# A change to a kernel

A Trainium2 kernel in raw Bass. Each change is traced through the code before it is run; then its result is given, and at the end why.

## The inputs

From the reference program:

~~~python
kernel_name = 'mk_xattn_seq_d4_seqx_r8_01e98c'
~~~

The reference program's inputs, by name, type and shape:

~~~text
x: float32 [16, 128, 256]
ctx_1024: float32 [16, 128, 128]
pos_1xS: int32 [1, 128]
mask_BxS_ik0: int32 [16, 128]
mask_BxS2_bk0: bool [16, 128]
L0_xattn_W_mem: float32 [256, 128]
L0_xattn_W_gate: float32 [256, 512]
L0_xattn_b_gate: float32 [256]
L0_xattn_norm_w: float32 [256]
L1_xattn_ln_in_w: float32 [256]
L1_xattn_ln_post_attn_w: float32 [256]
L1_xattn_ln_post_cross_w: float32 [256]
L1_xattn_v_qkv: float32 [256, 768]
L1_xattn_l_qkv: float32 [256, 768]
L1_xattn_v_dense: float32 [256, 256]
L1_xattn_l_dense: float32 [256, 256]
L1_xattn_cq_w: float32 [256, 128]
L1_xattn_ckv_w: float32 [128, 256]
L1_xattn_cdense_w: float32 [128, 256]
L1_xattn_v_gate: float32 [256, 688]
L1_xattn_v_up: float32 [256, 688]
L1_xattn_v_down: float32 [688, 256]
L1_xattn_l_gate: float32 [256, 688]
L1_xattn_l_up: float32 [256, 688]
L1_xattn_l_down: float32 [688, 256]
L2_xattn_ln_q_g: float32 [256]
L2_xattn_ln_q_b: float32 [256]
L2_xattn_Wq: float32 [256, 1024]
L2_xattn_Wkv: float32 [128, 2048]
L2_xattn_Wo: float32 [1024, 256]
L2_xattn_attn_gate: float32 [1]
L2_xattn_ln_ff_g: float32 [256]
L2_xattn_ln_ff_b: float32 [256]
L2_xattn_W1: float32 [256, 1024]
L2_xattn_W2: float32 [1024, 256]
L2_xattn_ff_gate: float32 [1]
L3_xattn_ln_q_g: float32 [256]
L3_xattn_ln_q_b: float32 [256]
L3_xattn_Wq: float32 [256, 1024]
L3_xattn_Wkv: float32 [128, 2048]
L3_xattn_Wo: float32 [1024, 256]
L3_xattn_attn_gate: float32 [1]
L3_xattn_ln_ff_g: float32 [256]
L3_xattn_ln_ff_b: float32 [256]
L3_xattn_W1: float32 [256, 1024]
L3_xattn_W2: float32 [1024, 256]
L3_xattn_ff_gate: float32 [1]
~~~

## The kernel

This version passes the check below. Parts that the changes do not touch are left out, as marked.

~~~python
from contextlib import ExitStack
import numpy as np
# ... lines 3 to 8 stand in the diff
ALU = mybir.AluOpType
ACT = mybir.ActivationFunctionType
AX_X = mybir.AxisListType.X
P = 128
B = 16
D = 256
DC = D // P
ROWS = 2
UNITS = 2
ITERS = B // (ROWS * UNITS)
TOK = ROWS * P
BANKS = 8
BANK = 512
HEADS = 16
# ... lines 23 to 27 left out
INNER = HEADS * HD2
IC = INNER // P
EXPERTS = 2
FF1 = 688
F1C = -(-FF1 // P)
FF2 = 1024
F2C = FF2 // P
# ... lines 35 to 38 left out
P_RING = 4
# ... lines 40 to 42 left out
def layout(parts):
    table, at = {}, 0
# ... lines 45 to 48 left out
W0, W0_COLS = layout([("mem", 1, D), ("gate", 2 * DC, D)])
W1A, W1A_COLS = layout([("qkv0", DC, 3 * D), ("qkv1", DC, 3 * D), ("dense0", DC, D), ("dense1", DC, D),
                        ("cq", DC, P), ("ckv", 1, 2 * P), ("cdense", 1, D)])
W1B, W1B_COLS = layout([("gate0", DC, F1C * P), ("up0", DC, F1C * P), ("gate1", DC, F1C * P),
                        ("up1", DC, F1C * P), ("down0", F1C, D), ("down1", F1C, D)])
# ... lines 54 to 60 stand in the diff
def here(*steps):
    return [(s, 0) for s in steps]
def ahead(*steps):
# ... lines 64 to 77 left out
def weave(slots, *sides):
    filled = [list(slot) for slot in slots]
    for steps, first, last in sides:
        n = last - first + 1
        for i, s in enumerate(steps):
            if s[0]:
                filled[first + i * n // len(steps)].append(s)
    return [s for slot in filled for s in slot]
def pre_memory(u):
    return [(k, u) for k in ("memT", "mem", "score0", "turn0", "mix0")]
def pre_self(u):
    return [("xvT", u), ("xlT", u), ("qk", u, 0), ("qk", u, 1), ("kT", u), ("v1", u), ("qT", u)] + spreads("self", u)
def spreads(kind, u):
    return [("spread", kind, u, b, half) for b in range(ROWS) for half in range(2)]
# ... lines 92 to 101 stand in the diff
        return [s for s in first[0:1] + second[0:1] + first[1:3] + second[1:2] + first[3:] + second[2:] if s[0]]
    return half(A_, here(*pre_memory(B_))) + half(B_, ahead(*norms) + ahead(*pre))
def steps_self(norms, pre):
# ... lines 105 to 108 left out
        for slot, steps in ((0, [("ck", u), ("cv", u), ("mask", u, 0), keys[0]]), (1, [keys[1], ("maskedT", u, 0)]),
                            (2, [("mask", u, 1)]), (3, [keys[2], ("maskedT", u, 1)]),
                            (4, [("dense", u), ("norm_cross", u)]), (5, [("scale", "cross", u), keys[3]]),
                            (6, [("nT", u)]), (7, [("cq", u)])):
# ... lines 113 to 121 left out
def steps_mlp1(norms, pre):
    def hidden(u):
        return [(k, u, e, j) for e in range(EXPERTS) for j in range(F1C // 2) for k in ("gate1", "up1")]
    h = len(hidden(A_))
    return weave([here(s) for s in hidden(A_) + hidden(B_) + [("down", A_), ("down", B_)]],
                 (here(*pre_mlp1(B_)), 0, h - 4),
                 (ahead(*norms), h, h + 2),
                 (ahead(*pre), 2 * h, 2 * h + 1),
                 (here(("end", A_)), 2 * h + 1, 2 * h + 1),
                 (here(("end", B_)), 2 * h + 1, 2 * h + 1))
def steps_attn2(norms, pre):
    def tail(u):
        return [("oT2", u, b, j) for b in range(ROWS) for j in range(2)] + [("wo", u), ("end", u)]
    n = ROWS * GROUPS
    return weave(attention([("media", A_), ("media", B_)]),
# ... lines 137 to 141 left out
def steps_ff2(norms, pre):
    def hidden(u):
        return [("w1", u, j) for j in range(F2C // 2)]
    h = F2C // 2
    return weave([here(s) for s in hidden(A_) + hidden(B_) + [("w2", A_), ("w2", B_)]],
                 (here(*pre_ff2(B_)), 0, 0),
                 (ahead(*norms), 1, h - 1),
                 (ahead(*pre), 2 * h - 1, 2 * h + 1),
                 (here(("end", A_), ("end", B_)), 2 * h + 1, 2 * h + 1))
PLAN = [(0, steps_memory, None, pre_memory), (1, steps_self, "self", pre_self),
        (1, steps_mlp1, "mlp", pre_mlp1), (2, steps_attn2, "q", pre_attn2),
        (2, steps_ff2, "ff", pre_ff2), (3, steps_attn2, "q", pre_attn2), (3, steps_ff2, "ff", pre_ff2)]
EVENTS = {
    "memT": "mm copied", "mem": "mm copied", "score0": "mm max exp", "turn0": "mm copied",
    "mix0": "mm rinv normed", "mixT": "mm copied", "gate0": "mm biased",
    "out0": "tanh gated fused stats aggr square mean eps rstd",
    "norm_self": "stats aggr square mean eps pow rstd", "norm_mlp": "stats aggr square mean eps pow rstd",
    "norm_cross": "stats aggr square mean eps rstd", "norm_q": "stats aggr eps rstd",
# ... lines 160 to 172 stand in the diff
        self.index = index
        self.layer, self.weave, norm, pre = PLAN[index]
        self.norms = [(f"norm_{norm}", u) for u in range(UNITS)] + [("scale", norm, u) for u in range(UNITS)] if norm else []
        self.pre = pre(A_)
        body = self.body = self.weave(self.norms, self.pre)
# ... lines 178 to 189 stand in the diff
        kind = step[0]
        before = PRIME.get((kind, event), 0) + self.base.get(kind, 0)
        return it * self.of_kind[kind] + (before + self.place[step] + 1)
    def earlier(self, step, n):
        same = sorted((s for s in self.place if s[0] == step[0]), key=self.place.get)
        at = self.place[step] - n
        return same[at % len(same)], -(at // len(same))
PHASES = []
for _i in range(len(PLAN)):
    PHASES.append(Phase(_i, PHASES[-1].after if PHASES else {}))
# ... lines 200 to 217 stand in the diff
                sems[kind, e] = ctx.enter_context(nc.semaphore(f"{kind}_{e}"))
        def sem(name):
            return ctx.enter_context(nc.semaphore(name))
        consts_in = sem("consts_in")
        weights_att = sem("weights_att")
        weights_ff = sem("weights_ff")
        x_in = [sem(f"x_in{u}") for u in range(UNITS)]
        xT_in = [sem(f"xT_in{u}") for u in range(UNITS)]
        ctx_in = [sem(f"ctx_in{u}") for u in range(UNITS)]
# ... lines 227 to 230 left out
        zeroed = sem("zeroed")
        primed = sem("primed")
# ... lines 233 to 247 stand in the diff
        rinv = sb("rinv", [P, 2, QUAD])
        rsum0 = sb("rsum0", [P, UNITS, ROWS])
# ... lines 250 to 264 left out
        vec = sb("vec", [P, DC * 11])
# ... lines 266 to 282 left out
        def qk_of(u, b):
            return o[u][:, b * BANK:(b + 1) * BANK]
# ... lines 285 to 290 stand in the diff
            w = head_width(kind) + 1
            at = ROWS * HEADS * (HD1 + 1) if kind == "cross" else 0
# ... lines 293 to 295 left out
        views = []
        for u in range(UNITS):
# ... lines 298 to 302 left out
            w.coT = h[:, 1792:2048]
            w.qT2 = h[:, 0:IC * TOK].rearrange("p (m t) -> p m t", m=IC)
# ... lines 305 to 310 stand in the diff
            w.k2 = kbd[u][:, :].rearrange("p (m b s t) -> p m b s t", m=IC, b=ROWS, s=2)
            w.x0 = o[u][:, 0:512].rearrange("p (b d) -> p b d", b=ROWS)
# ... lines 313 to 320 left out
        def out_of(kind, u, b, g):
            w = head_width(kind)
            at = {"self": b * D, "cross": 512 + b * P, "media": b * INNER}[kind] + (1024 if kind != "media" else 0)
            return o[u][:, at + g * QUAD * w:at + (g + 1) * QUAD * w].rearrange("p (h w) -> p h w", w=w)
        def rows(it, u):
            return bass.ds(it * (UNITS * ROWS) + u * ROWS, ROWS)
        def row(it, u, b):
# ... lines 328 to 333 stand in the diff
            return [s for s in ph.own if s[0] in LAST and s[1] == u][0]
        def run(eng, stages, ready=None):
# ... lines 336 to 350 left out
        ATT_LOADS = {1: 1, 3: 2, 5: 3}
        FF_LOADS = {0: 1, 2: 2, 4: 3, 6: 4}
# ... lines 353 to 355 left out
        def _(sp):
            for dst, src in ((rope_tab, "rope_tab"), (token, "token"), (pos_i, "pos"), (tt, "tt"), (media, "media"),
                             (gates, "gates"), (ident, "ident"), (causal, "causal"), (head_rows, "head_rows"),
                             (vec, "vec"), (rows0, "rows0")):
                sp.dma_start(dst[:, :] if len(dst.shape) == 2 else dst[:, :, :], dram[src]).then_inc(consts_in, 16)
            sp.dma_start(w_ff[:, 0:W0_COLS], dram["w0"]).then_inc(weights_ff, 16)
            sp.dma_start(w_att[:, 0:W1A_COLS], dram["w1a"]).then_inc(weights_att, 16)
            for (kind, event), n in PRIME.items():
                if n:
                    sp.sem_inc(sems[kind, event], n)
            sp.sem_inc(primed, 1)
            def load_ctx(ph, it, u, reader):
                wait(sp, ph, it, reader, "mm", back=1)
                sp.dma_start(ctxT[u][:, :].rearrange("p (b t) -> p b t", b=ROWS),
                             dram["ctxT"][:, rows(it, u), :]).then_inc(ctx_in[u], 16)
            def ended(ph):
                wait(sp, ph, ITERS - 1, ("end", B_), "done")
            for ph in PHASES:
                if ph.index == 0:
                    with sp.Fori(0, ITERS) as it:
                        for u in range(UNITS):
                            wait(sp, ph, it, ("gate0", u), "mm", back=1)
# ... lines 378 to 380 left out
                            wait(sp, ph, it, ("out0", u), "fused", back=1)
                            sp.dma_start(views[u].x0, dram["x"][:, rows(it, u), :]).then_inc(x_in[u], 16)
                if ph.index == 1:
                    for u in range(UNITS):
                        wait(sp, PHASES[0], ITERS - 1, ("mem", u), "mm")
                        load_ctx(ph, 0, u, ("cv", u))
                    ended(PHASES[0])
                    sp.dma_start(w_ff[:, 0:W1B_COLS], dram["w1b"]).then_inc(weights_ff, 16)
# ... lines 389 to 392 left out
                    sp.dma_start(w_att[:, 0:W2A_COLS], dram["w2a"]).then_inc(weights_att, 16)
                if ph.index in (3, 5):
                    reader = lambda u: ("v2", u, ROWS - 1, 1)
                    for u in range(UNITS):
                        before, last = (PHASES[1], ("cv", u)) if ph.index == 3 else (PHASES[3], reader(u))
                        wait(sp, before, ITERS - 1, last, "mm")
                        load_ctx(ph, 0, u, reader(u))
                    ended(PHASES[ph.index - 1])
                    sp.dma_start(w_ff[:, 0:W2B_COLS], dram["w2b" if ph.index == 3 else "w3b"])\
                      .then_inc(weights_ff, 16)
# ... lines 403 to 405 left out
                    if ph.index == 3:
                        ended(ph)
                        sp.dma_start(w_att[:, 0:W2A_COLS], dram["w3a"]).then_inc(weights_att, 16)
                if ph.index == 6:
                    with sp.Fori(0, ITERS) as it:
                        for u in range(UNITS):
                            wait(sp, ph, it, ("end", u), "done")
                            sp.dma_start(out[:, rows(it, u), :], x_all[:, rows(it, u), :]).then_inc(out_done, 16)
            sp.wait_ge(out_done, 16 * ITERS * UNITS)
        @block.tensor
# ... lines 416 to 421 stand in the diff
                bank = ps[dst_of]
                for i, src in enumerate(blocks):
# ... lines 424 to 432 left out
            def mem(ph, it, s, bank):
# ... lines 434 to 438 left out
            def score0(ph, it, s, bank):
# ... lines 440 to 442 left out
                wait(pe, ph, it, ("memT", u), "copied")
# ... lines 444 to 451 left out
            def mix0(ph, it, s, bank):
                u = s[1]
                wait(pe, ph, it, ("turn0", u), "copied")
                wait(pe, ph, it, ("mem", u), "copied")
# ... lines 456 to 462 left out
            def gate0(ph, it, s, bank):
                u = s[1]
                wg = weight(w_ff, W0, "gate")
                wait(pe, ph, it, ("mixT", u), "copied")
# ... lines 467 to 471 left out
            def expertT(ph, it, s, bank):
                u, e = s[1], 0 if s[0] == "xvT" else 1
                wait(pe, ph, it, ("scale", "self" if ph.index == 1 else "mlp", u), "xn")
                turn(s, ph.bank[s], [xn[u][:, b, e, c * P:(c + 1) * P] for c in range(DC) for b in range(ROWS)])
            def qk(ph, it, s, bank):
# ... lines 477 to 484 left out
            def v1(ph, it, s, bank):
# ... lines 486 to 492 left out
            def qkT(ph, it, s, bank):
                u, at = s[1], 0 if s[0] == "qT" else D
                wait(pe, ph, it, ("qk", u, ROWS - 1), "sum")
                turn(s, ph.bank[s], [qk_of(u, b)[:, at + c * P:at + (c + 1) * P] for b in range(ROWS) for c in range(DC)])
            def scores(ph, it, s, bank):
                kind, u, b, g = s[1:]
# ... lines 499 to 522 left out
            def values(ph, it, s, bank):
                kind, u, b, g = s[1:]
# ... lines 525 to 532 left out
            def maskedT(ph, it, s, bank):
# ... lines 534 to 536 left out
            def dense(ph, it, s, bank):
# ... lines 538 to 545 left out
            def nT(ph, it, s, bank):
                u = s[1]
                wait(pe, ph, it, ("scale", {1: "cross", 3: "q", 5: "q", 4: "ff", 6: "ff"}[ph.index], u), "xn")
                turn(s, ph.bank[s], [xn[u][:, b, 0, c * P:(c + 1) * P] for c in range(DC) for b in range(ROWS)])
            def cq(ph, it, s, bank):
                u = s[1]
                wait(pe, ph, it, ("nT", u), "copied")
# ... lines 553 to 555 left out
            def ctx_here(ph, it, u):
                pe.wait_ge(ctx_in[u], it * 16 + 16 * (CTX_BEFORE[ph.index] + 1))
            def ck(ph, it, s, bank):
# ... lines 559 to 561 left out
            def cv(ph, it, s, bank):
# ... lines 563 to 567 left out
            def coT(ph, it, s, bank):
                u = s[1]
                wait(pe, ph, it, ("values", "cross", u, ROWS - 1, GROUPS - 1), "normed")
                turn(s, ph.bank[s], [o[u][:, 1536 + b * P:1536 + (b + 1) * P] for b in range(ROWS)])
            def cdense(ph, it, s, bank):
                u = s[1]
                wait(pe, ph, it, ("coT", u), "copied")
# ... lines 575 to 578 left out
            def hidden1(ph, it, s, bank):
                u, e, j = s[1:]
                wait(pe, ph, it, ("xvT" if e == 0 else "xlT", u), "copied")
# ... lines 582 to 588 left out
            def down(ph, it, s, bank):
                u = s[1]
                wait(pe, ph, it, ("up1", u, EXPERTS - 1, F1C // 2 - 1), "h")
                for b in range(ROWS):
                    for e in range(EXPERTS):
                        for f in range(F1C):
                            t = mm(bank[:, b * D:(b + 1) * D], views[u].h1[:, e, f, b * P:(b + 1) * P],
                                   weight(w_ff, W1B, f"down{e}")[:, f, :], e + f == 0, e == 1 and f == F1C - 1)
# ... lines 597 to 608 stand in the diff
                if j == 0:
                    ctx_here(ph, it, u)
                for k in range(2):
# ... lines 612 to 615 left out
            def v2(ph, it, s, bank):
                u, b, j = s[1:]
                at = INNER + j * BANK
                done(mm(bank[:, :], ctxT[u][:, b * P:(b + 1) * P], weight(w_att, W2A, "kv")[:, 0, at:at + BANK],
                        True, True), s)
            def oT2(ph, it, s, bank):
                u, b, j = s[1:]
                wait(pe, ph, it, ("values", "media", u, b, GROUPS - 1), "normed")
# ... lines 624 to 655 stand in the diff
            pe.wait_ge(setup_v, 5)
            pe.matmul(ps[0][:, 0:2 * HD1], pos_hot, rope_tab[:], start=True, stop=True).then_inc(setup_pe, 1)
            pe.wait_ge(setup_v, VECTOR_SETUP)
            pe.wait_ge(primed, 1)
            holder = {}
            def job(ph, it, s):
                k = ph.bank[s]
                if k in holder:
# ... lines 664 to 666 left out
                    wait(pe, p, when, held, EMPTIED[held[0]])
# ... lines 668 to 671 left out
            def apart(ph, it, s):
                if s not in ph.bank:
                    return
                if s in ph.prologue and it == 0 and s == [t for t in ph.prologue if t in ph.bank][0]:
                    if ph.index in ATT_LOADS:
                        pe.wait_ge(weights_att, 16 * ATT_LOADS[ph.index])
                        pe.wait_ge(zeroed, 1 if ph.index == 1 else 2)
                    else:
                        pe.wait_ge(weights_ff, 16 * FF_LOADS[ph.index])
                job(ph, it, s)
            for ph in PHASES:
                for p, when, s in between(ph):
                    apart(p, when, s)
                for k, (p, when, s) in holder.items():
# ... lines 686 to 689 left out
                    wait(pe, p, when, s, EMPTIED[s[0]])
# ... lines 691 to 700 left out
        def _(dve):
            def done(ins, s, event):
                ins.then_inc(sems[s[0], event], 1)
            def copy(ph, it, s, dst, src):
                wait(dve, ph, it, s, "mm")
                done(dve.tensor_copy(dst, src), s, "copied")
            def mem(ph, it, s, bank):
# ... lines 708 to 721 left out
            def gate0(ph, it, s, bank):
# ... lines 723 to 725 left out
            def spread(ph, it, s, of):
# ... lines 727 to 736 left out
            def out0(ph, it, s, bank):
# ... lines 738 to 746 left out
                wait(dve, ph, it, s, "fused")
                spread(ph, it, s, lambda b: w.fused[:, b, :])
            def norm(ph, it, s, bank):
                u = s[1]
                if s[0] == "norm_cross":
                    wait(dve, ph, it, ("dense", u), "added")
                else:
                    wait(dve, PHASES[ph.index - 1], it, ("end", u), "done")
                spread(ph, it, s, lambda b: x_all[:, row(it, u, b), :])
            def scale(ph, it, s, bank):
                which, u = s[1:]
                wait(dve, ph, it, ("norm_" + which, u), "rstd")
                if which == "mlp":
                    wait(dve, ph, it, ("xlT", u), "mm", back=1)
# ... lines 761 to 767 stand in the diff
                        for e in range(EXPERTS):
                            t = dve.tensor_scalar(xn[u][:, b, e:e + 1, :], x_b, rstd[:, u, b, e:e + 1], None, ALU.mult)
# ... lines 770 to 775 left out
            def qk(ph, it, s, bank):
# ... lines 777 to 789 left out
            def scores(ph, it, s, bank):
# ... lines 791 to 795 left out
            def values(ph, it, s, bank):
                kind, u, b, g = s[1:]
# ... lines 798 to 806 left out
            def dense(ph, it, s, bank):
# ... lines 808 to 810 left out
                done(dve.tensor_tensor(x_u, bank[:, :].rearrange("p (b d) -> p b d", b=ROWS), x_u, ALU.add), s, "added")
            def up1(ph, it, s, bank):
                u, e, j = s[1:]
                wait(dve, ph, it, ("gate1", u, e, j), "silu")
# ... lines 815 to 817 left out
            def k2(ph, it, s, bank):
                u, j = s[1:]
                wait(dve, ph, it, s, "mm")
                for h in range(2):
                    part = slice(h * HD2, (h + 1) * HD2)
# ... lines 823 to 828 stand in the diff
                if ph.index == 0:
                    wait(dve, ph, it, ("out0", u), "rstd")
# ... lines 831 to 842 left out
                    t = dve.scalar_tensor_tensor(out=x_u, in0=r, scalar=tgates[:, n:n + 1], in1=x_u,
                                                 op0=ALU.mult, op1=ALU.add)
# ... lines 845 to 851 stand in the diff
            dve.tensor_scalar(pos_f[:, 1, :], pos_f[:, 0, :], 0.0, float(P), ALU.is_lt, ALU.mult).then_inc(setup_v, 1)
            dve.wait_ge(setup_v, 2)
# ... lines 854 to 877 left out
            def ready(ph):
                if ph.index in (1, 3):
                    dve.wait_ge(zeroed, 1 if ph.index == 1 else 2)
            run(dve, stages, ready)
        @block.scalar
        def _(act):
            def done(ins, s, event):
                ins.then_inc(sems[s[0], event], 1)
            def copy(ph, it, s, dst, src, scale=1.0, event="copied", func=ACT.Copy):
                wait(act, ph, it, s, "mm")
                done(act.activation(dst, src, func, scale=scale), s, event)
            def memT(ph, it, s, bank):
                copy(ph, it, s, views[s[1]].memT, bank[:, :].rearrange("p (c t) -> p c t", c=DC), D ** -0.5)
            def score0(ph, it, s, bank):
                u = s[1]
                wait(act, ph, it, s, "max")
                for b in range(ROWS):
                    t = act.activation(p_ring[u][:, b * P:(b + 1) * P], bank[:, b * P:(b + 1) * P], ACT.Exp,
                                       bias=nmax[:, u, b:b + 1], accum_out=rsum0[:, u, b:b + 1])
# ... lines 897 to 901 left out
            def out0(ph, it, s, bank):
                w = views[s[1]]
                wait(act, ph, it, ("gate0", s[1]), "biased")
                done(act.activation(w.z, w.z, ACT.Tanh, scale=0.5), s, "tanh")
            def expertT(ph, it, s, bank):
                u, e = s[1], 0 if s[0] == "xvT" else 1
                at = VEC["self_w" if ph.index == 1 else "mlp_w"]
                wait(act, ph, it, s, "mm")
                for c in range(DC):
                    t = act.activation(xT[u][:, e, c, :], bank[:, c * TOK:(c + 1) * TOK], ACT.Copy,
                                       scale=vec[:, at + c:at + c + 1])
                done(t, s, "copied")
            def v1(ph, it, s, bank):
                copy(ph, it, s, v_view("self", s[1])[:, :, :, 0:HD1],
                     bank[:, :].rearrange("p (b h d) -> p b h d", b=ROWS, h=HEADS))
            def qT(ph, it, s, bank):
                copy(ph, it, s, views[s[1]].qT1, bank[:, :].rearrange("p (b c t) -> p b c t", b=ROWS, c=DC), HD1 ** -0.5)
            def scores(ph, it, s, bank):
                i = ph.place[s]
                wait(act, ph, it, s, "max")
                before, back = ph.earlier(("turn",) + s[1:], P_RING)
                wait(act, ph, it, before, "copied", back)
                for j in range(QUAD):
                    part = slice(j * P, (j + 1) * P)
                    t = act.activation(p_ring[i % P_RING][:, part], bank[:, part], ACT.Exp,
                                       bias=nmax[:, i % P_RING, j:j + 1])
                done(t, s, "exp")
            def kT(ph, it, s, bank):
                wait(act, ph, it, spreads("self", s[1])[-1], "done", back=1)
                copy(ph, it, s, views[s[1]].k_flat, bank[:, :], event="flat")
            def ck(ph, it, s, bank):
                wait(act, ph, it, spreads("cross", s[1])[-1], "done", back=1)
                copy(ph, it, s, views[s[1]].ck_flat, bank[:, 0:TOK], event="flat")
            def maskedT(ph, it, s, bank):
                u, b = s[1:]
                copy(ph, it, s, views[u].oT1[:, b, :, :, :],
                     bank[:, :].rearrange("p (e c t) -> p e c t", e=EXPERTS, c=DC))
            def nT(ph, it, s, bank):
# ... lines 940 to 955 stand in the diff
                copy(ph, it, s, v_view("cross", s[1])[:, :, :, 0:HDC],
                     bank[:, 0:TOK].rearrange("p (b h d) -> p b h d", b=ROWS, h=HEADS))
            def coT(ph, it, s, bank):
                copy(ph, it, s, views[s[1]].coT, bank[:, 0:TOK])
            def gate1(ph, it, s, bank):
                before, back = ph.earlier(s, 2)
                wait(act, ph, it, ("up1",) + before[1:], "h", back)
                copy(ph, it, s, silu[ph.place[s] % 2], bank[:, :], event="silu", func=ACT.Silu)
            def q2(ph, it, s, bank):
# ... lines 965 to 967 left out
            def v2(ph, it, s, bank):
                u, b, j = s[1:]
                copy(ph, it, s, v_view("media", u)[:, b, j * 8:(j + 1) * 8, 0:HD2],
# ... lines 971 to 984 stand in the diff
            act.wait_ge(primed, 1)
            def ready(ph):
                if ph.index in (1, 3):
                    act.wait_ge(zeroed, 1 if ph.index == 1 else 2)
            run(act, stages, ready)
        @block.gpsimd
        def _(pool):
            def done(ins, s, event):
                ins.then_inc(sems[s[0], event], 1)
            def to_rstd(ph, it, s, bank):
# ... lines 995 to 1015 left out
            def qk(ph, it, s, bank):
                u, b = s[1:]
                wait(pool, ph, it, s, "halves")
                done(pool.tensor_tensor(qk_of(u, b), *rot_of(u, b), ALU.add), s, "sum")
            def mask(ph, it, s, bank):
                u, b = s[1:]
                wait(pool, ph, it, ("values", "self", u, b, GROUPS - 1), "normed")
# ... lines 1023 to 1026 left out
            def spread_keys(ph, it, s, bank):
                kind, u, b, half = s[1:]
                w = views[u]
                wait(pool, ph, it, ({"self": "kT", "cross": "ck"}[kind], u), "flat")
                if (b, half) == (0, 0):
                    other, back = ("cross", 1) if kind == "self" else ("self", 0)
                    wait(pool, ph, it, ("scores", other, u, ROWS - 1, GROUPS - 1), "exp", back)
                n = HEADS // 2
                if kind == "self":
                    src, rows_of = w.k_flat[:, (2 * b + half) * P:(2 * b + half + 1) * P], head_rows[:, 0:n]
                else:
# ... lines 1038 to 1044 stand in the diff
            def ready(ph):
                if ph.index == 0:
                    for u in range(UNITS):
# ... lines 1048 to 1050 left out
                if ph.index == 3:
                    wait(pool, PHASES[1], ITERS - 1, ("end", B_), "done")
# ... lines 1053 to 1063 left out
def wide(w, cols):
    return np.concatenate([w, np.zeros((w.shape[0], cols - w.shape[1]), w.dtype)], axis=1)
def kernel(**inputs):
# ... lines 1067 to 1105 left out
    part = np.arange(P)[:, None]
# ... lines 1107 to 1118 left out
~~~

## The check

Each version is built for the chip and then run in the instruction-level simulator with its race detector on. The run must end, and the outputs must be finite and agree with the reference within bounds. A version can fail by a data race, a semaphore race, a deadlock, NaN or inf, wrong values, a read of memory that it has not written, or a refusal by the build. The simulator fills memory that was never written with NaN and refuses most reads of bytes that still belong to an earlier tile.

## Change 1, to the kernel above

~~~diff
--- before.py
+++ after.py
@@ -3,6 +3,7 @@
 import concourse.bass as bass
 from concourse import mybir
 F32 = mybir.dt.float32
+F32R = mybir.dt.float32r
 BF16 = mybir.dt.bfloat16
 I32 = mybir.dt.int32
 U8 = mybir.dt.uint8
@@ -54,7 +55,8 @@
 W2A, W2A_COLS = layout([("q", DC, INNER), ("kv", 1, 2 * INNER), ("o", IC, D)])
 W2B, W2B_COLS = layout([("w1", DC, FF2), ("w2", F2C, D)])
 WA_COLS = max(W1A_COLS, W2A_COLS)
-WF_COLS = max(W0_COLS, W1B_COLS, W2B_COLS)
+WF_COLS = max(W0_COLS, W1B_COLS, 2 * W2B_COLS) + DC * BANK
+PIECE = 512
 VEC = {n: DC * i for i, n in enumerate(
     ["self_w", "cross_w", "mlp_w", "q_g2", "q_b2", "ff_g2", "ff_b2", "q_g3", "q_b3", "ff_g3", "ff_b3"])}
 A_, B_ = range(UNITS)
@@ -92,10 +94,10 @@
 def pre_mlp1(u):
     return [("xvT", u), ("xlT", u)]
 def pre_attn2(u):
-    return ([("nT", u)] + [("k2", u, j) for j in range(IC // 2)]
+    return ([("nT2", u)] + [("k2", u, j) for j in range(IC // 2)]
             + [("v2", u, b, j) for b in range(ROWS) for j in range(2)] + [("q2", u, j) for j in range(IC // 2)])
 def pre_ff2(u):
-    return [("nT", u)]
+    return [("nT2", u)]
 def steps_memory(norms, pre):
     def half(u, first):
         second = here(("mixT", u), ("gate0", u), ("out0", u), ("end", u))
@@ -160,13 +162,14 @@
     "norm_ff": "stats aggr eps rstd", "scale": "xn", "spread": "done",
     "xvT": "mm copied", "xlT": "mm copied", "qk": "mm halves sum", "v1": "mm copied", "qT": "mm copied",
     "kT": "mm flat", "scores": "mm max exp", "turn": "mm copied", "values": "mm rinv normed",
-    "mask": "done", "maskedT": "mm copied", "dense": "mm added", "nT": "mm copied", "cq": "mm copied", "ck": "mm flat",
+    "mask": "done", "maskedT": "mm copied", "dense": "mm added", "nT": "mm copied",
+    "nT2": "mm wide hi lo", "round": "done", "split": "lo hi", "cq": "mm copied", "ck": "mm flat",
     "cv": "mm copied", "coT": "mm copied", "cdense": "mm", "gate1": "mm silu", "up1": "mm h",
-    "down": "mm", "q2": "mm copied", "k2": "mm copied", "v2": "mm copied", "oT2": "mm copied",
-    "wo": "mm", "w1": "mm gelu", "w2": "mm", "end": "done",
+    "down": "mm", "q2": "mm copied", "k2": "mm copied", "v2": "mm copied", "oT2": "mm hi lo",
+    "wo": "mm", "w1": "mm gelu hi lo", "w2": "mm", "end": "done",
 }
 EVENTS = {kind: events.split() for kind, events in EVENTS.items()}
-EMPTIED = {k: e[-1] for k, e in EVENTS.items()} | {"qk": "halves"}
+EMPTIED = {k: e[-1] for k, e in EVENTS.items()} | {"qk": "halves", "nT2": "wide", "w1": "gelu"}
 LAST = {"cdense", "down", "wo", "w2"}
 class Phase:
     def __init__(self, index, before):
@@ -178,12 +181,22 @@
         self.prologue = [s for s, early in body if early]
         self.own = [s for s, early in body if not early]
         self.of_kind, self.place = {}, {}
+        self.once = [("w", i) for i in range(W2B_COLS // PIECE)] if index in (4, 6) else []
+        if index in (3, 5):
+            self.once = [(name, i) for name in ("q", "o") for i in range(4)]
         for s in self.prologue + self.own:
             n = self.of_kind.get(s[0], 0)
             self.place[s] = n
             self.of_kind[s[0]] = n + 1
         self.base = dict(before)
         self.after = {k: before.get(k, 0) + ITERS * self.of_kind.get(k, 0) for k in {*before, *self.of_kind}}
+        for kind in ("round", "split"):
+            for i, piece in enumerate(self.once):
+                self.place[(kind,) + piece] = i
+            self.of_kind[kind] = 0
+            self.after[kind] = before.get(kind, 0) + len(self.once)
+        rounds, splits = ([(kind,) + piece for piece in self.once] for kind in ("round", "split"))
+        self.once = rounds[0:1] + [s for pair in zip(rounds[1:] + [None], splits) for s in pair if s]
         jobs = [s for s, _ in body if "mm" in EVENTS[s[0]]]
         self.bank = {s: i % BANKS for i, s in enumerate(jobs)}
     def count(self, step, event, it):
@@ -200,18 +213,36 @@
 def between(ph):
     if ph is PHASES[0]:
         return [(ph, 0, s) for s in ph.norms + ph.pre]
-    old = PHASES[ph.index - 1] if ph else PHASES[-1]
-    return [(ph, 0, s) if early else (old, ITERS - 1, s)
-            for s, early in (old.weave(ph.norms, ph.pre) if ph else old.weave([], []))]
+    if ph is None:
+        return [(PHASES[-1], ITERS - 1, s) for s, _ in PHASES[-1].weave([], [])]
+    old = PHASES[ph.index - 1]
+    steps = [(ph, 0, s) if early else (old, ITERS - 1, s) for s, early in old.weave(ph.norms, ph.pre)]
+    if ph.index == 3:
+        q = [s for s in ph.once if s[1] == "q"]
+        at = steps.index((ph, 0, ("q2", A_, 0)))
+        return steps[:at] + [(ph, 0, s) for s in q] + steps[at:] + [(ph, 0, s) for s in ph.once[len(q):]]
+    until = steps.index((ph, 0, ("q2", A_, 0))) if ph.index == 5 else len(steps)
+    out, done = [], 0
+    for i, s in enumerate(steps):
+        n = min(len(ph.once), -(-len(ph.once) * (i + 1) // until))
+        out += [(ph, 0, t) for t in ph.once[done:n]] + [s]
+        done = n
+    return out
 PRIME = {(k, EMPTIED[k]): max(ph.of_kind.get(k, 0) for ph in PHASES) for k in EVENTS}
 for _k in LAST:
     del PRIME[_k, "mm"]
-for _k, _e in (("cv", "mm"), ("v2", "mm"), ("mem", "mm"), ("gate0", "mm"), ("out0", "fused"), ("qk", "sum"), ("nT", "mm"), ("xlT", "mm")):
+for _k, _e in (("cv", "mm"), ("v2", "mm"), ("mem", "mm"), ("gate0", "mm"), ("out0", "fused"), ("qk", "sum"), ("nT2", "mm"), ("nT", "mm"), ("xlT", "mm")):
     PRIME[_k, _e] = max(ph.of_kind.get(_k, 0) for ph in PHASES)
 def build(nc, dram, out):
     with ExitStack() as ctx:
         def sb(name, shape, dt=F32):
             return ctx.enter_context(nc.sbuf_tensor(name, shape, dt))
+        twins = {}
+        def sb_twin(name, shape):
+            with nc.sbuf_tensor(name, shape, F32) as buf:
+                pass
+            twins[name] = ctx.enter_context(nc.sbuf_tensor(f"{name}_rounded", shape, F32R))
+            return buf
         sems = {}
         for kind, events in EVENTS.items():
             for e in events:
@@ -233,15 +264,15 @@
         out_done = sem("out_done")
         settled = {n: sem(f"settled_{n}") for n in ("vector", "tensor")}
         x_all = sb("x_all", [P, B, D])
-        w_att = sb("w_att", [P, WA_COLS])
-        w_ff = sb("w_ff", [P, WF_COLS])
+        w_att = sb_twin("w_att", [P, WA_COLS])
+        w_ff = sb_twin("w_ff", [P, WF_COLS])
         ctxT = [sb(f"ctxT{u}", [P, TOK]) for u in range(UNITS)]
-        xn = [sb(f"xn{u}", [P, ROWS, EXPERTS, D]) for u in range(UNITS)]
-        xT = [sb(f"xT{u}", [P, EXPERTS, DC, TOK]) for u in range(UNITS)]
-        hT = [sb(f"hT{u}", [P, EXPERTS * F1C * TOK]) for u in range(UNITS)]
+        xn = [sb_twin(f"xn{u}", [P, ROWS, EXPERTS, D]) for u in range(UNITS)]
+        xT = [sb_twin(f"xT{u}", [P, EXPERTS, DC, TOK]) for u in range(UNITS)]
+        hT = [sb_twin(f"hT{u}", [P, EXPERTS * F1C * TOK]) for u in range(UNITS)]
         kbd = [sb(f"kbd{u}", [P, IC * ROWS * 2 * P]) for u in range(UNITS)]
         v = [sb(f"v{u}", [P, ROWS * HEADS * (HD2 + 1)]) for u in range(UNITS)]
-        o = [sb(f"o{u}", [P, ROWS * INNER]) for u in range(UNITS)]
+        o = [sb_twin(f"o{u}", [P, ROWS * INNER]) for u in range(UNITS)]
         p_ring = [sb(f"p{i}", [P, BANK]) for i in range(P_RING)]
         pT_ring = [sb(f"pT{i}", [P, BANK]) for i in range(PT_RING)]
         nmax = sb("nmax", [P, P_RING, QUAD])
@@ -285,6 +316,22 @@
         def weight(buf, table, name):
             at, chunks, width = table[name]
             return buf[:, at:at + chunks * width].rearrange("p (c n) -> p c n", c=chunks)
+        def rounded(ap):
+            return bass.AP(twins[ap.tensor.name], ap.offset, ap.ap)
+        def piece(s):
+            name, i = s[1:]
+            part = slice(i * PIECE, (i + 1) * PIECE)
+            if name == "w":
+                return w_ff[:, part], w_ff[:, W2B_COLS:][:, part]
+            if name == "o":
+                return w_att[:, W2A["o"][0]:][:, part], o_low[:, part]
+            return w_att[:, part], q_low(i // 2)[:, (i % 2) * PIECE:(i % 2 + 1) * PIECE]
+        ff_low = w_ff[:, W2B_COLS:2 * W2B_COLS]
+        o_low = w_ff[:, 2 * W2B_COLS:2 * W2B_COLS + IC * D]
+        def q_low(c):
+            return hT[c][:, IC * TOK:IC * TOK + INNER]
+        def x_low(u, c):
+            return xn[u][:, c, 1, :]
         def head_width(kind):
             return {"self": HD1, "cross": HDC, "media": HD2}[kind]
         def v_view(kind, u):
@@ -305,6 +352,7 @@
             w.oT2 = w.qT2
             w.h1 = h[:, :].rearrange("p (e f t) -> p e f t", e=EXPERTS, f=F1C)
             w.h2 = h[:, 0:F2C * TOK].rearrange("p (f t) -> p f t", f=F2C)
+            w.h2_low = o[u][:, :].rearrange("p (f t) -> p f t", f=F2C)
             w.k_flat = h[:, 512:1024]
             w.ck_flat = h[:, 2048:2304]
             w.k1 = kbd[u][:, :].rearrange("p (b h t) -> p b h t", b=ROWS, h=HEADS)
@@ -328,6 +376,9 @@
             return bass.ds(it * (UNITS * ROWS) + (u * ROWS + b), 1)
         def wait(eng, ph, it, step, event, back=0):
             eng.wait_ge(sems[step[0], event], ph.count(step, event, it - back))
+        def wait_split(eng, ph, name, i):
+            s = ("split", name, i)
+            eng.wait_ge(sems["split", "hi"], PRIME["split", "hi"] + ph.base.get("split", 0) + ph.place[s] + 1)
         def settle(eng, name):
             eng.sem_inc(settled[name], 1)
         def final(ph, u):
@@ -416,6 +467,10 @@
         def _(pe):
             def mm(dst, lhsT, rhs, first, last):
                 return pe.matmul(dst, lhsT, rhs, start=first, stop=last)
+            def mm3(dst, lhsT, rhs, first, last):
+                mm(dst, rounded(lhsT[0]), rounded(rhs[0]), first, False)
+                mm(dst, rounded(lhsT[0]), rounded(rhs[1]), False, False)
+                return mm(dst, rounded(lhsT[1]), rounded(rhs[0]), False, last)
             def done(ins, s):
                 ins.then_inc(sems[s[0], "mm"], 1)
             def turn(s, dst_of, blocks):
@@ -597,12 +652,15 @@
                 done(t, s)
             def q2(ph, it, s, bank):
                 u, j = s[1:]
-                wait(pe, ph, it, ("nT", u), "copied")
+                wait(pe, ph, it, ("nT2", u), "lo")
+                if j == 0:
+                    wait_split(pe, ph, "q", 3)
                 for k in range(2):
-                    m = 2 * j + k
+                    part = slice((2 * j + k) * P, (2 * j + k + 1) * P)
                     for c in range(DC):
-                        t = mm(bank[:, k * TOK:(k + 1) * TOK], weight(w_att, W2A, "q")[:, c, m * P:(m + 1) * P],
-                               xT[u][:, 0, c, :], c == 0, c == DC - 1)
+                        t = mm3(bank[:, k * TOK:(k + 1) * TOK],
+                                (weight(w_att, W2A, "q")[:, c, part], q_low(c)[:, part]),
+                                (xT[u][:, 0, c, :], x_low(u, c)), c == 0, c == DC - 1)
                 done(t, s)
             def k2(ph, it, s, bank):
                 u, j = s[1:]
@@ -624,32 +682,41 @@
                 turn(s, ph.bank[s], [o[u][:, b * INNER + m * P:b * INNER + (m + 1) * P] for m in range(4 * j, 4 * j + 4)])
             def wo(ph, it, s, bank):
                 u = s[1]
-                wait(pe, ph, it, ("oT2", u, ROWS - 1, 1), "copied")
+                wait(pe, ph, it, ("oT2", u, ROWS - 1, 1), "lo")
+                wait_split(pe, ph, "o", 3)
                 for b in range(ROWS):
                     for m in range(IC):
-                        t = mm(bank[:, b * D:(b + 1) * D], views[u].oT2[:, m, b * P:(b + 1) * P],
-                               weight(w_att, W2A, "o")[:, m, :], m == 0, m == IC - 1)
+                        low = b * INNER + m * P
+                        t = mm3(bank[:, b * D:(b + 1) * D],
+                                (views[u].oT2[:, m, b * P:(b + 1) * P], o[u][:, low:low + P]),
+                                (weight(w_att, W2A, "o")[:, m, :], o_low[:, m * D:(m + 1) * D]), m == 0, m == IC - 1)
                 done(t, s)
             def w1(ph, it, s, bank):
                 u, j = s[1:]
-                wait(pe, ph, it, ("nT", u), "copied")
+                wait(pe, ph, it, ("nT2", u), "lo")
+                if j == 0:
+                    wait_split(pe, ph, "w", 3)
                 for k in range(2):
-                    f = 2 * j + k
+                    part = slice((2 * j + k) * P, (2 * j + k + 1) * P)
                     for c in range(DC):
-                        t = mm(bank[:, k * TOK:(k + 1) * TOK], weight(w_ff, W2B, "w1")[:, c, f * P:(f + 1) * P],
-                               xT[u][:, 0, c, :], c == 0, c == DC - 1)
+                        t = mm3(bank[:, k * TOK:(k + 1) * TOK],
+                                (weight(w_ff, W2B, "w1")[:, c, part], weight(ff_low, W2B, "w1")[:, c, part]),
+                                (xT[u][:, 0, c, :], x_low(u, c)), c == 0, c == DC - 1)
                 done(t, s)
             def w2(ph, it, s, bank):
                 u = s[1]
-                wait(pe, ph, it, ("w1", u, F2C // 2 - 1), "gelu")
+                wait(pe, ph, it, ("w1", u, F2C // 2 - 1), "lo")
+                wait_split(pe, ph, "w", 7)
                 for b in range(ROWS):
                     for f in range(F2C):
-                        t = mm(bank[:, b * D:(b + 1) * D], views[u].h2[:, f, b * P:(b + 1) * P],
-                               weight(w_ff, W2B, "w2")[:, f, :], f == 0, f == F2C - 1)
+                        part = slice(b * P, (b + 1) * P)
+                        t = mm3(bank[:, b * D:(b + 1) * D], (views[u].h2[:, f, part], views[u].h2_low[:, f, part]),
+                                (weight(w_ff, W2B, "w2")[:, f, :], weight(ff_low, W2B, "w2")[:, f, :]),
+                                f == 0, f == F2C - 1)
                 done(t, s)
             stages = dict(memT=memT, mem=mem, score0=score0, turn0=turn0, mix0=mix0, mixT=mixT, gate0=gate0,
                           xvT=expertT, xlT=expertT, qk=qk, v1=v1, qT=qkT, kT=qkT, scores=scores, turn=turn_p,
-                          values=values, maskedT=maskedT, dense=dense, nT=nT, cq=cq, ck=ck, cv=cv, coT=coT,
+                          values=values, maskedT=maskedT, dense=dense, nT=nT, nT2=nT, cq=cq, ck=ck, cv=cv, coT=coT,
                           cdense=cdense, gate1=hidden1, up1=hidden1, down=down, q2=q2, k2=k2, v2=v2, oT2=oT2,
                           wo=wo, w1=w1, w2=w2)
             pe.wait_ge(consts_in, 16 * 11)
@@ -761,7 +828,7 @@
                 elif which == "cross":
                     wait(dve, ph, it, ("maskedT", u, ROWS - 1), "mm")
                 else:
-                    wait(dve, ph, it, ("nT", u), "mm", back=1)
+                    wait(dve, ph, it, ("nT" if which == "self" else "nT2", u), "mm", back=1)
                 for b in range(ROWS):
                     x_b = x_all[:, row(it, u, b), :]
                     if which in ("self", "mlp"):
@@ -823,6 +890,28 @@
                     t = dve.tensor_copy(views[u].k2[part, 2 * j:2 * j + 2, :, h, :],
                                         bank[part, :].rearrange("p (m b t) -> p m b t", m=2, b=ROWS))
                 done(t, s, "copied")
+            def split(ph, it, s, bank):
+                high, low = piece(s)
+                wait(dve, ph, it, ("round",) + s[1:], "done")
+                done(dve.tensor_tensor(rounded(low), high, low, ALU.subtract), s, "lo")
+            def nT2(ph, it, s, bank):
+                u = s[1]
+                wait(dve, ph, it, s, "hi")
+                low = xn[u][:, :, 1, :]
+                done(dve.tensor_tensor(rounded(low), low, xT[u][:, 0, :, :], ALU.subtract), s, "lo")
+            def oT2(ph, it, s, bank):
+                u, b, j = s[1:]
+                low = o[u][:, b * INNER + j * BANK:b * INNER + (j + 1) * BANK].rearrange("p (m t) -> p m t", m=4)
+                wait(dve, ph, it, s, "hi")
+                done(dve.tensor_tensor(rounded(low), bank[:, :].rearrange("p (m t) -> p m t", m=4),
+                                       views[u].oT2[:, 4 * j:4 * j + 4, b * P:(b + 1) * P], ALU.subtract), s, "lo")
+            def w1(ph, it, s, bank):
+                u, j = s[1:]
+                high, low = (h[:, 2 * j:2 * j + 2, :] for h in (views[u].h2, views[u].h2_low))
+                wait(dve, ph, it, s, "gelu")
+                done(dve.tensor_copy(rounded(high), low), s, "hi")
+                wait(dve, ph, it, s, "hi")
+                done(dve.tensor_tensor(rounded(low), low, high, ALU.subtract), s, "lo")
             def end(ph, it, s, bank):
                 u = s[1]
                 x_u = x_all[:, rows(it, u), :]
@@ -845,7 +934,8 @@
                 done(t, s, "done")
             stages = dict(mem=mem, score0=score0, mix0=mix0, gate0=gate0, out0=out0, norm_self=norm, norm_cross=norm,
                           norm_mlp=norm, norm_q=norm, norm_ff=norm, scale=scale, qk=qk, scores=scores, turn=turn,
-                          values=values, dense=dense, up1=up1, k2=k2, end=end)
+                          values=values, dense=dense, up1=up1, k2=k2, end=end, split=split, nT2=nT2,
+                          oT2=oT2, w1=w1)
             dve.wait_ge(consts_in, 16 * 11)
             dve.tensor_copy(pos_f[:, 0, :], pos_i[:, :]).then_inc(setup_v, 1)
             dve.wait_ge(setup_v, 1)
@@ -940,16 +1030,21 @@
                 u = s[1]
                 wait(act, ph, it, s, "mm")
                 for c in range(DC):
-                    if ph.index == 1:
-                        at = VEC["cross_w"] + c
-                        t = act.activation(xT[u][:, 0, c, :], bank[:, c * TOK:(c + 1) * TOK], ACT.Copy,
-                                           scale=vec[:, at:at + 1])
-                    else:
-                        name = "q" if ph.index in (3, 5) else "ff"
-                        g, a = (VEC[f"{name}_{x}{ph.layer}"] + c for x in "gb")
-                        t = act.activation(xT[u][:, 0, c, :], bank[:, c * TOK:(c + 1) * TOK], ACT.Identity,
-                                           scale=vec[:, g:g + 1], bias=vec[:, a:a + 1])
+                    at = VEC["cross_w"] + c
+                    t = act.activation(xT[u][:, 0, c, :], bank[:, c * TOK:(c + 1) * TOK], ACT.Copy,
+                                       scale=vec[:, at:at + 1])
                 done(t, s, "copied")
+            def nT2(ph, it, s, bank):
+                u = s[1]
+                name = "q" if ph.index in (3, 5) else "ff"
+                wait(act, ph, it, s, "mm")
+                for c in range(DC):
+                    g, a = (VEC[f"{name}_{x}{ph.layer}"] + c for x in "gb")
+                    t = act.activation(x_low(u, c), bank[:, c * TOK:(c + 1) * TOK], ACT.Identity,
+                                       scale=vec[:, g:g + 1], bias=vec[:, a:a + 1])
+                done(t, s, "wide")
+                wait(act, ph, it, s, "wide")
+                done(act.activation(rounded(xT[u][:, 0, :, :]), xn[u][:, :, 1, :], ACT.Copy), s, "hi")
             def cq(ph, it, s, bank):
                 copy(ph, it, s, views[s[1]].cqT, bank[:, 0:TOK], HDC ** -0.5)
             def cv(ph, it, s, bank):
@@ -971,14 +1066,14 @@
                      bank[:, :].rearrange("p (h d) -> p h d", d=HD2))
             def oT2(ph, it, s, bank):
                 u, b, j = s[1:]
-                copy(ph, it, s, views[u].oT2[:, 4 * j:4 * j + 4, b * P:(b + 1) * P],
-                     bank[:, :].rearrange("p (m t) -> p m t", m=4))
+                copy(ph, it, s, rounded(views[u].oT2[:, 4 * j:4 * j + 4, b * P:(b + 1) * P]),
+                     bank[:, :].rearrange("p (m t) -> p m t", m=4), event="hi")
             def w1(ph, it, s, bank):
                 u, j = s[1:]
-                copy(ph, it, s, views[u].h2[:, 2 * j:2 * j + 2, :], bank[:, :].rearrange("p (f t) -> p f t", f=2),
+                copy(ph, it, s, views[u].h2_low[:, 2 * j:2 * j + 2, :], bank[:, :].rearrange("p (f t) -> p f t", f=2),
                      event="gelu", func=ACT.Gelu)
             stages = dict(memT=memT, score0=score0, turn0=turn0, mixT=mixT, out0=out0, xvT=expertT, xlT=expertT,
-                          v1=v1, qT=qT, kT=kT, ck=ck, scores=scores, maskedT=maskedT, nT=nT, cq=cq, cv=cv, coT=coT, gate1=gate1,
+                          v1=v1, qT=qT, kT=kT, ck=ck, scores=scores, maskedT=maskedT, nT=nT, nT2=nT2, cq=cq, cv=cv, coT=coT, gate1=gate1,
                           q2=q2, v2=v2, oT2=oT2, w1=w1)
             act.wait_ge(consts_in, 16 * 11)
             act.activation(tgates[:, :], gates[:, :], ACT.Tanh).then_inc(setup_a, 1)
@@ -1038,7 +1133,20 @@
                     src, rows_of = w.ck_flat[:, b * P:(b + 1) * P], head_rows[:, (half + 1) * n:(half + 2) * n]
                 done(pool.tensor_tensor(w.k1[:, b, half * n:(half + 1) * n, :], src.unsqueeze(1).broadcast_to([P, n, P]),
                                         rows_of.unsqueeze(2).broadcast_to([P, n, P]), ALU.mult), s, "done")
-            stages = dict(spread=spread_keys, out0=to_rstd, norm_self=to_rstd, norm_mlp=to_rstd,
+            def round_piece(ph, it, s, bank):
+                high, low = piece(s)
+                if ph.index in ATT_LOADS:
+                    pool.wait_ge(weights_att, 16 * ATT_LOADS[ph.index])
+                else:
+                    pool.wait_ge(weights_ff, 16 * FF_LOADS[ph.index])
+                if ph.index == 3:
+                    wait(pool, PHASES[2], ITERS - 1, ("down", s[2] // 2 if s[1] == "q" else B_), "mm")
+                done(pool.tensor_copy(rounded(low), high), s, "done")
+            def split(ph, it, s, bank):
+                high, _ = piece(s)
+                wait(pool, ph, it, s, "lo")
+                done(pool.tensor_copy(rounded(high), high), s, "hi")
+            stages = dict(round=round_piece, split=split, spread=spread_keys, out0=to_rstd, norm_self=to_rstd, norm_mlp=to_rstd,
                           norm_cross=to_rstd, norm_q=to_rstd, norm_ff=to_rstd, qk=qk, mask=mask)
             pool.wait_ge(setup_v, VECTOR_SETUP)
             pool.wait_ge(primed, 1)
~~~

### Trace

1. Hunks in order.
 - F32R is added. `WF_COLS` grows and `PIECE = 512`.
 - `nT` becomes `nT2` in the attn2 and ff2 prologues.
 - New events are `round: done` and `split: lo hi`, with `hi`/`lo` on `nT2`, `oT2` and `w1`; `EMPTIED` gains `nT2: wide` and `w1: gelu`.
 - `Phase.once` lists the weight pieces, with new places and `after` counts.
 - `between` inserts them, specially for phase 3. `PRIME` gains `nT2 mm`.
 - `sb_twin` gives F32R twins of w_att, w_ff, xn, xT, hT and o.
 - `rounded`, `piece`, `q_low`, `o_low`, `ff_low`, `x_low`, `h2_low` and `wait_split` are added.
 - PE uses `mm3` in q2, wo, w1 and w2.
 - DVE gains split, nT2, oT2 and w1; ACT gains nT2 and rounded oT2, and redirects w1; Pool gains round_piece and the second half of split.

2. Sizes. INNER is 1024 and IC is 8. W1B is 6144 + 3072 = 9216 columns and W2B is 4096, so `WF_COLS` = 9216 + 1024 = 10240. `ff_low` is 4096..8192 and `o_low` is 8192..10240, which ends exactly at the buffer's end. `q_low(c)` is hT[c] 2048..3072, also the exact end, and h2 and qT2 stay below 2048. Growth over the old 9216 columns is 4 KiB per partition. Several allocations are left out, so the total cannot be formed.

3. Pieces. q pieces 0..3 cover w_att 0..2048, and `q_low(i // 2)` places them as chunk c = 0, 0, 1, 1. o starts at 4096 and has four pieces. w has eight; `wait_split("w", 3)` covers w1 and `wait_split("w", 7)` covers w2. The addresses agree.

4. nT2. Could ACT overwrite `x_low` while an earlier q2 reads it? ACT waits for nT2's `mm`, and PE issues that after the previous iteration's q2. The Trainium skill's tensor engine page says matmuls complete in program order, so that read has ended. `wide`, then `hi`, then DVE's `lo` are each waited for, and q2 waits for `lo`. The write into `xn[..., 1, :]` follows phase 2's xlT on PE in the same way. This place is ordered.

5. `scale` now waits for `nT2 mm` with back=1. In phase 3, iteration 0, base is 0, of_kind is 2 and PRIME is 2, so the thresholds are 1 and 2, met by priming. The xn reads of phase 2 are ordered through down, end, norm and rstd. Closed.

6. w1. ACT writes gelu into `o`, DVE copies it rounded into hT, waits for its own `hi`, and subtracts in place. Each semaphore step is explicit. oT2 subtracts into o after ACT's `hi`; its bank is held until `lo`, which is `EMPTIED`. Both are ordered within their step.

7. The `once` order. For phase 3, the code is `self.once = rounds[0:1] + [s for pair in zip(rounds[1:] + [None], splits) for s in pair if s]`. By index: 0 Rq0, 1 Rq1, 2 Sq0, 3 Rq2, 4 Sq1, 5 Rq3, 6 Sq2, 7 Ro0, 8 Sq3, 9 Ro1, 10 So0, and so on to 15 So3.

8. The phase 3 branch of `between` has `q = [s for s in ph.once if s[1] == "q"]`. It gives Rq0, Rq1, Sq0, Rq2, Sq1, Rq3, Sq2, Sq3, eight entries. The rest is `ph.once[len(q):]`, from index 8: Sq3, Ro1, So0 and so on. Is the filtered list the same as the first eight? No: index 7 is Ro0 and Sq3 is index 8. Ro0 is therefore never inserted and Sq3 is inserted twice, once before `("q2", A_, 0)` and once at the end.

9. What the second Sq3 does. On DVE it waits for `("round", "q", 3)`, threshold 4, long since met, then issues `tensor_tensor(rounded(low), high, low, SUBTRACT)` on hT[1] 2560..3072. On Pool it waits for `lo` ≥ 4, also already met, then writes w_att 1536..2048 again.

10. Who reads those bytes? PE's `q2` waits `wait_split(pe, ph, "q", 3)`, which is hi ≥ 0 + 0 + 3 + 1 = 4. The first Sq3 supplies that fourth `hi`. q2(A, 2) and q2(A, 3) then read `weight(...,"q")[:, 1, 512:1024]` and `q_low(1)[:, 512:1024]`, exactly piece q3. Does anything order the second writes after these reads? In `steps_mlp1`, h = 12; the pre steps fill slots 24 and 25, and q2(A, 0) is pre step 9, after down B. The later ends of A and B wait on down, which precedes q2 on PE. They do not wait for q2, and neither `split` function waits on PE. The write and the reads are unordered.

11. A second pair: DVE's second Sq3 reads `high` while Pool's first Sq3 writes `rounded(high)` with increment `hi` = 4. DVE split never waits for `hi`. This is unordered also.

12. Further consequence of the missing Ro0. Phase 3 makes 7 `round` increments. DVE's So3 has place 7 and waits for round ≥ 8. Pool's following round belongs to phase 4, after the phase 3 loop, which needs DVE's norm stats. Pool's So3 needs lo ≥ 8, which the extra Sq3 fills, so Pool passes into that loop and stops there for DVE. A hang would follow; lines 336 to 350 of `run` are left out, but the printed lists already give the counts.

13. Phases 4 to 6 take consecutive slices `ph.once[done:n]`, so each piece appears once there. Phase 5 starts its pieces behind `ATT_LOADS[5]`, whose load waits for phase 3's end, so `o_low` is free.

14. Forecast. The duplicated Sq3 rewrites q weights and their low part beside PE's q2 reads with no ordering, in the phase 2 to 3 transition. The hang at So3 comes later in the same DVE list, after the racing instruction. A data race is expected to be reported first, with deadlock as the alternative if the detector passes over it.

Verdict before the run: it fails with a data race (chance of passing: 3 in 100).

### Result

The version read memory that it had not written, or went out of bounds.

~~~text
RuntimeError: Attempt to read data for sbuf tensor xT0 (id: 17) accessed memory that's potentially conflicting with
  - xT0_rounded (line 244, 
~~~

## Trying a fix

The message, cut after `line 244,`, refuses a read through `xT0` (id 17) of bytes conflicting with `xT0_rounded`. `sb_twin` gives both names one address. ACT's `nT2` writes `rounded(xT[u][:, 0, :, :])`; after `hi`, DVE's added `nT2` subtracts the same bytes as plain `xT[u]`. Waiting orders the accesses but leaves the bytes with the twin. A repair must read them through the tensor that wrote them. DVE's `split` (`low` from Pool), `oT2` and `w1` (`high`) make the same slip; their other operand is freshly written plain. Reading through `rounded` at these four places keeps the twins and the arithmetic. Steps 8 and 12 also hold: `ph.once[len(q):]` repeats split q 3 and loses round o 0, so the remainder must be selected by name.

~~~diff
--- before.py
+++ after.py
@@ -221,5 +221,6 @@
         q = [s for s in ph.once if s[1] == "q"]
         at = steps.index((ph, 0, ("q2", A_, 0)))
-        return steps[:at] + [(ph, 0, s) for s in q] + steps[at:] + [(ph, 0, s) for s in ph.once[len(q):]]
+        rest = [s for s in ph.once if s[1] != "q"]
+        return steps[:at] + [(ph, 0, s) for s in q] + steps[at:] + [(ph, 0, s) for s in rest]
     until = steps.index((ph, 0, ("q2", A_, 0))) if ph.index == 5 else len(steps)
     out, done = [], 0
@@ -894,10 +895,10 @@
                 high, low = piece(s)
                 wait(dve, ph, it, ("round",) + s[1:], "done")
-                done(dve.tensor_tensor(rounded(low), high, low, ALU.subtract), s, "lo")
+                done(dve.tensor_tensor(rounded(low), high, rounded(low), ALU.subtract), s, "lo")
             def nT2(ph, it, s, bank):
                 u = s[1]
                 wait(dve, ph, it, s, "hi")
                 low = xn[u][:, :, 1, :]
-                done(dve.tensor_tensor(rounded(low), low, xT[u][:, 0, :, :], ALU.subtract), s, "lo")
+                done(dve.tensor_tensor(rounded(low), low, rounded(xT[u][:, 0, :, :]), ALU.subtract), s, "lo")
             def oT2(ph, it, s, bank):
                 u, b, j = s[1:]
@@ -905,5 +906,5 @@
                 wait(dve, ph, it, s, "hi")
                 done(dve.tensor_tensor(rounded(low), bank[:, :].rearrange("p (m t) -> p m t", m=4),
-                                       views[u].oT2[:, 4 * j:4 * j + 4, b * P:(b + 1) * P], ALU.subtract), s, "lo")
+                                       rounded(views[u].oT2[:, 4 * j:4 * j + 4, b * P:(b + 1) * P]), ALU.subtract), s, "lo")
             def w1(ph, it, s, bank):
                 u, j = s[1:]
@@ -912,5 +913,5 @@
                 done(dve.tensor_copy(rounded(high), low), s, "hi")
                 wait(dve, ph, it, s, "hi")
-                done(dve.tensor_tensor(rounded(low), low, high, ALU.subtract), s, "lo")
+                done(dve.tensor_tensor(rounded(low), low, rounded(high), ALU.subtract), s, "lo")
             def end(ph, it, s, bank):
                 u = s[1]
~~~

Each residual subtraction now reads its rounded operand through the twin that wrote it, and phase 3 inserts eight rounds and eight splits once each, so thresholds up to 8 are met. No storage or semaphore is added. The open risks are mixed F32 and F32R inputs on DVE, whether a later plain write takes bytes back from the twin, and a left-out plain reader. The printed orderings otherwise hold, which favours a pass. Chance of passing: 72 in 100.

The patched version deadlocked.

~~~text
DeadlockException: Deadlock detected!
simulate(): machine quiescent with 31 timeline(s) still parked — deadlock:
  core 0 I-10377: parked on SemWait { wait: SyncWait { sync_type: semaphore, id: 208, ant_name: Some("v2_mm"), wait_mode: sem_ge_imm, wait_value: Some(9), wait_reg: None }, receive_overhead_ns: 8 }
  core 0 I-10379: parked on DeviceAcquire { device: Engine { engine: Activation, component: WAIT_STAGE }, role: OTHER, parts: DeviceParts { mask: 65535, mode: 0 } }
  core 0 I-10381: parked on DeviceAcquire { device: Engine { engine: Activation, component: WAIT_STAGE }, role: OTHER, parts: DeviceParts { mask: 65535, mode: 0 } }
  core 0 I-10383: parked on DeviceAcquire { device: Engine { engine: Activation, component: WAIT_STAGE }, role: OTHER, parts: DeviceParts { mask: 65535, mode: 0 } }
[cut]
~~~

### A second try, on top of the first

The refused read is gone; a deadlock that it hid shows. The cut list has ACT waiting for `v2_mm` ≥ 9: PRIME 8, base 0, place 0, plus 1, so phase 3's first `v2` never issued. In `steps_mlp1`, slot 24 puts `v2(A, 0, 0)` before slot 25's `down(B)`. PE is likely held there by phase 2's `down(A)` bank, awaiting `end(A)`; that rests on left-out lines of `job`. On DVE both `end` steps follow `q2`, and `between` inserts the q splits before `q2`. Split q 2 needs a Pool round waiting for `down(B)`'s `mm`, behind the stalled `v2`: a cycle. Without splits DVE reached `end(A)` freely. The ends must precede the splits; placing them just before the q pieces keeps them after both downs and leaves the pieces' own guards intact.

~~~diff
--- before.py
+++ after.py
@@ -220,7 +220,9 @@
     if ph.index == 3:
         q = [s for s in ph.once if s[1] == "q"]
+        ends = [s for s in steps if s[2][0] == "end"]
+        steps = [s for s in steps if s[2][0] != "end"]
         at = steps.index((ph, 0, ("q2", A_, 0)))
         rest = [s for s in ph.once if s[1] != "q"]
-        return steps[:at] + [(ph, 0, s) for s in q] + steps[at:] + [(ph, 0, s) for s in rest]
+        return steps[:at] + ends + [(ph, 0, s) for s in q] + steps[at:] + [(ph, 0, s) for s in rest]
     until = steps.index((ph, 0, ("q2", A_, 0))) if ph.index == 5 else len(steps)
     out, done = [], 0
~~~

DVE now runs `end(A)` and `end(B)` before any phase 3 split, so PE can leave the held bank, issue `down(B)` and release Pool's rounds. Order between the two ends and every count stay the same, and PE's own job order is untouched. Later phases have no round that waits for PE. The bank explanation rests on left-out code, and phases 3 to 6 have not been shown to finish, so another hidden fault remains possible. Chance of passing: 77 in 100.

The patched version passed the check.

The runs confirm that the refused read is gone and that placing the ends before the q pieces removes the deadlock; the version was not run on a chip. Both faults are cured and the rounding is kept. All four q splits now stand behind `end(B)`. Splits q 0 and q 1, whose rounds wait only for `down(A)`, can therefore no longer run beside `down(B)`. Only `end(A)` stands in the cycle described. The first try's sentence that the printed orderings otherwise hold was false, since the q splits stood before `end(A)` while the round of q 2 waits for `down(B)`. Its remark that the other operand is freshly written plain does not fit `oT2`, whose other operand is the PSUM bank, which has no twin. That PE was held by the bank of `down(A)` is a guess at left-out lines of `job`. No run tested the three sibling reads or the `rest` list alone.

## Why change 1 failed

Two rules decide. The first comes from the message and the stated check: in most reads, bytes must be read under the name that last wrote them, and a wait does not change the name. Before the change the reads of these buffers were safe because each buffer had only one name. The address, bytes and waits stay the same under the repair. The printed code indicates that a chip would read the same finished bytes, since `hi` is waited for (not run). This read troubles only the checker.

The second rule comes from the code's waits and the second run. On an engine that runs its list in order, a step that frees something for PE must not stand behind a step that needs PE work which PE reaches only after that thing is freed. Before the change, the DVE list held no `split`, so nothing there before `end(A)` needed `down(B)`. The q splits made that link through Pool's rounds. With the ends first, `end(A)` needs only `down(A)`, and PE can go on to `down(B)`. Which wait held PE rests on left-out lines, but the pass after this reordering alone bears the cycle out.

The trace in hindsight. Step 4 is true about the order but missed the first fault. It followed `wide`, `hi` and `lo`, called the place ordered, and never asked under which name DVE reads what ACT wrote as `rounded(...)`. Step 6 did the same for `w1` and `oT2`, and step 9 quoted the plain `low` of `split` without noticing it. No step examined `sb_twin`, where the plain tensor ends before the twin opens; with the stated refusal of bytes that belong to an earlier tile, that pointed to the failure before any run.

Step 5 reaches a true result by a wrong route. `norm` waits with `it`, so the first norm of phase 3 waits for `end` of phase 2's iteration 0, which says nothing of the last iteration's reads of `xn`. Those are ordered through the last iteration's `up1` steps that stand before `scale` on DVE and wait for PE work issued after `xlT`.

Steps 8 and 10 hold: the duplicated q 3 and its unordered writes stand in the printed lists. They come after `nT2(A)` in the DVE list, so the first run did not reach them, and the first try removed them before any run could show their effects. Step 12 looked for a hang only in the lost `Ro0`. Step 10 had the slots of `down` B and `q2(A, 0)` and the later ends in hand. Setting these beside Pool's wait for `down` in `round_piece` would have raised the question of what the ends now wait behind. Step 14 ranked a later fault first.

To carry over. When a change gives one SBUF buffer a second name for a rounded dtype, check for every read that it uses the name of the last writer of those bytes, beside checking the waits. When it also inserts steps into an engine's list, check what every later step in that list now waits behind.
